# A change to a kernel

A Trainium2 kernel in raw Bass. Each change is traced through the code before it is run; then its result is given, and at the end why.

## The inputs

From the reference program:

~~~python
kernel_name = 'mk_xattn_ffn_d4_seqx_r8_09b288'
~~~

The reference program's inputs, by name, type and shape:

~~~text
x: float32 [4, 256, 256]
ctx_1024: float32 [4, 512, 128]
mask_BxS2_bf1: bool [4, 512]
L0_xattn_Wq: float32 [256, 256]
L0_xattn_bq: float32 [256]
L0_xattn_Wk: float32 [128, 256]
L0_xattn_bk: float32 [256]
L0_xattn_Wv: float32 [128, 256]
L0_xattn_bv: float32 [256]
L0_xattn_Wkv_dca: float32 [128, 512]
L0_xattn_bkv_dca: float32 [512]
L0_xattn_qn_w: float32 [16]
L0_xattn_qn_b: float32 [16]
L0_xattn_kn_w: float32 [16]
L0_xattn_kn_b: float32 [16]
L0_xattn_kn_dca_w: float32 [16]
L0_xattn_kn_dca_b: float32 [16]
L0_xattn_Wo: float32 [256, 256]
L0_xattn_bo: float32 [256]
L0_ffn_w_gate: float32 [256, 1024]
L0_ffn_w_up: float32 [256, 1024]
L0_ffn_w_down: float32 [1024, 256]
L1_xattn_Wq: float32 [256, 2048]
L1_xattn_Wk: float32 [128, 2048]
L1_xattn_Wv: float32 [128, 2048]
L1_xattn_Wo: float32 [2048, 256]
L1_xattn_gq: float32 [128]
L1_xattn_gk: float32 [128]
L1_ffn_in_gamma: float32 [256]
L1_ffn_in_beta: float32 [256]
L1_ffn_agg_w: float32 [256, 256]
L1_ffn_agg_b: float32 [256]
L1_ffn_pn_gamma: float32 [256]
L1_ffn_pn_beta: float32 [256]
L1_ffn_d1_w: float32 [256, 1024]
L1_ffn_d1_b: float32 [1024]
L1_ffn_d2_w: float32 [1024, 256]
L1_ffn_d2_b: float32 [256]
L1_ffn_bc_w: float32 [256, 256]
L1_ffn_bc_b: float32 [256]
L1_ffn_gate_w: float32 [256, 256]
L1_ffn_gate_b: float32 [256]
L1_ffn_out_gamma: float32 [256]
L1_ffn_out_beta: float32 [256]
L2_xattn_Wq: float32 [256, 2048]
L2_xattn_Wk: float32 [128, 1024]
L2_xattn_Wv: float32 [128, 1024]
L2_xattn_Wo: float32 [2048, 256]
L2_ffn_gate_w: float32 [64, 256]
L2_ffn_experts_w1: float32 [64, 176, 256]
L2_ffn_experts_w2: float32 [64, 256, 176]
L2_ffn_shared_gate_up: float32 [704, 256]
L2_ffn_shared_down: float32 [256, 352]
L3_xattn_Wq: float32 [256, 2048]
L3_xattn_Wk: float32 [128, 1024]
L3_xattn_Wv: float32 [128, 1024]
L3_xattn_Wo: float32 [2048, 256]
L3_ffn_gate_w: float32 [256, 32]
L3_ffn_w_gate: float32 [32, 256, 96]
L3_ffn_w_up: float32 [32, 256, 96]
L3_ffn_w_down: float32 [32, 96, 256]
~~~

## The kernel

This version passes the check below. Parts that the changes do not touch are left out, as marked.

~~~python
from contextlib import ExitStack
import concourse.bass as bass
from concourse import mybir
from concourse.alu_op_type import AluOpType as ALU
ACT = mybir.ActivationFunctionType
AX_X = mybir.AxisListType.X
F32 = mybir.dt.float32
F32R = mybir.dt.float32r
BF16 = mybir.dt.bfloat16
U8 = mybir.dt.uint8
P = 128
BATCH = 4
TOKENS = 1024
TT = TOKENS // P
D = 256
DC = D // P
KEYS = 512
KT = KEYS // P
CW = 128
HEADS = 16
# ... lines 21 to 26 left out
def wait_for(engine, semaphore, count):
    if not isinstance(count, int) or count > 0:
        engine.wait_ge(semaphore, count)
class Stage:
# ... lines 31 to 38 left out
    def sbuf(self, name, shape, dtype=F32):
        return self.stack.enter_context(self.nc.sbuf_tensor(f"{self.name}_{name}", shape, dtype))
# ... lines 41 to 44 left out
    def sem(self, name):
        self.semaphores.append(self.nc.alloc_semaphore(name=f"{self.name}_{name}"))
        return self.semaphores[-1]
    def sems(self, *names):
        return [self.sem(n) for n in names]
    def block(self):
# ... lines 51 to 70 stand in the diff
        self.m, self.dram = m, dram
        self.ctx = st.sbuf("ctx", [P, BATCH * KT, CW])
        self.ctx_t = st.sbuf("ctx_t", [CW, BATCH * KEYS])
        self.loaded, self.high_done = st.sems("ctx_loaded", "ctx_high_done")
    def sync(self, sp):
        sp.dma_start(self.ctx[:], self.dram["ctx"].rearrange("(t p) c -> p t c", p=P)).then_inc(self.loaded, 16)
        sp.dma_start(self.ctx_t[:], self.dram["ctx_t"]).then_inc(self.loaded, 16)
    def piece(self, n):
        m, half = self.m, self.PIECES // 2
        at = slice(n % half * BANK, (n % half + 1) * BANK)
# ... lines 81 to 83 left out
    def keep_high(self, act, n):
        of, high, _ = self.piece(n)
        act.wait_ge(self.loaded, 32)
        act.copy(high, of).then_inc(self.high_done, 1)
    def keep_low(self, dve, n):
        of, high, low = self.piece(n)
        dve.wait_ge(self.high_done, n + 1)
        dve.tensor_tensor(low, of, high.bitcast(F32), ALU.subtract)
class Norm:
    EPS = 1e-5
    SETS = 2
    def __init__(self, st, m, banks, whole=False, parts=False, keep=False):
        self.m, self.banks, self.whole, self.parts, self.keep = m, banks, whole, parts, keep
# ... lines 97 to 102 left out
        (self.stats_done, self.moments_done, self.spread_done, self.rstd_done, self.xn_done, self.turned, self.high_done,
         self.low_done) = st.sems("norm_stats_done", "norm_moments_done", "norm_spread_done", "norm_rstd_done",
                                  "norm_xn_done", "norm_turned", "norm_high_done", "norm_low_done")
        self.kept = self.low_done if parts else self.high_done
    def ready(self, engine):
        engine.wait_ge(self.kept, TT)
# ... lines 109 to 146 left out
    def gpsimd(self, pool):
        for n in range(self.SETS):
            at = slice(self.set_of(n)[0], self.set_of(n)[-1] + 1)
            pool.wait_ge(self.spread_done, n + 1)
            pool.tensor_tensor(self.rstd[:, at], self.spread[:, at], self.m.minus_half[:, at], ALU.pow).then_inc(self.rstd_done, 1)
    def tensor(self, pe, use=None):
        def use_tile(t):
            if use and t >= 0:
                pe.wait_ge(self.high_done, t + 1)
                use(t)
        for t in range(TT):
            pe.wait_ge(self.xn_done, t + 1)
            wait_for(pe, self.kept, t - 1)
            for c in range(DC):
                last = pe.transpose(self.banks[t % 2][:, c * P:(c + 1) * P], self.xn[:, t % self.slots, c * P:(c + 1) * P],
                                    self.m.ident[:])
            last.then_inc(self.turned, 1)
            use_tile(t - 1)
        use_tile(TT - 1)
    def scalar(self, act, after=None):
# ... lines 167 to 174 left out
def rms_stage(nc, m, dram, name, weights):
    sets = HEADS * P // BANK
    per_set = HEADS // sets
    key_tiles = BATCH * KT
# ... lines 179 to 182 left out
    with Stage(nc, m, name) as st:
        wk = st.sbuf("wk", [CW, HEADS * P])
        wq = st.sbuf("wq", [P, DC, HEADS * P])
# ... lines 186 to 197 left out
        turn_bank = st.banks("turn", 2)
        unit_bank = st.banks("unit", 4)
        norm = Norm(st, m, turn_bank, parts=True)
# ... lines 201 to 203 left out
        def set_of(n, k, q):
            kind, g, _ = units[ends[n]]
            count = per_set * (key_tiles if kind == "k" else TT)
            return (k if kind == "k" else q)[:, g * count:(g + 1) * count]
        def sums_of(unit):
            kind, g, t = unit
# ... lines 210 to 212 left out
            def _(sp):
                sp.dma_start(wk[:], dram["wk_all"]).then_inc(k_loaded, 16)
                weights.sync_first(sp)
                for n in range(2):
                    sp.wait_ge(row_kept, n + 1)
                    sp.dma_start(dram["rms"].rearrange("h t p -> (h t) p")[n * P:(n + 1) * P], rms_row[:, n, :]).then_inc(stored, 16)
                sp.wait_ge(stored, 32)
# ... lines 220 to 272 left out
            def _(dve):
                norm.vector(dve)
                def invert(n):
                    dve.wait_ge(root_done, n + 1)
                    dve.reciprocal(set_of(n, k_rms, m.q_rms), set_of(n, k_root, q_root)).then_inc(rms_done, 1)
                for n, unit in enumerate(units):
                    dve.wait_ge(squared, n + 1)
                    dve.tensor_reduce(sums_of(unit), squares[:, n % 4, :].rearrange("p (h d) -> p h d", h=per_set), AX_X,
                                      ALU.add).then_inc(added, 1)
                    if n - 4 in ends:
                        invert(ends.index(n - 4))
                invert(len(ends) - 1)
            @block.gpsimd
            def _(pool):
                pool.memset(eps_columns[:, 0:1], RMS_EPS).then_inc(cleared, 1)
                pool.memset(eps_columns[:, 1:2], RMS_EPS * P).then_inc(cleared, 1)
                norm.gpsimd(pool)
                pool.wait_ge(high_done, 1)
                pool.tensor_tensor(wk_low[:], wk[:], wk_high[:].bitcast(F32), ALU.subtract).then_inc(low_done, 1)
                pool.wait_ge(high_done, 2)
                pool.tensor_tensor(wq_low[:], wq[:], wq_high[:].bitcast(F32), ALU.subtract).then_inc(low_done, 1)
class HeadWeights:
    def __init__(self, st, dram, qk_norm):
        self.dram, self.qk_norm = dram, qk_norm
        self.wq = st.sbuf("wq", [P, 2, D])
# ... lines 298 to 300 left out
        self.loaded = st.sems("w_loaded0", "w_loaded1")
# ... lines 302 to 304 left out
    def load(self, sp, h, g, slot):
        for to, of, n in ((self.wq, "wq", h), (self.wk, "wk", g), (self.wv_t, "wv_t", g), (self.wo, "wo", h)):
# ... lines 307 to 313 left out
class Products:
# ... lines 315 to 318 left out
        self.loaded, self.product_made, self.product_kept = st.sems("p_loaded", "p_product_made", "p_product_kept")
    def sync(self, sp):
        for to, of in self.given:
            sp.dma_start(to[:], of.rearrange("h p n -> p h n")).then_inc(self.loaded, 16)
    def tensor(self, pe, h):
        wq, wk, wv_t, wo = [to for to, _ in self.given]
        if h == 0:
            pe.wait_ge(self.loaded, 16 * len(self.given))
        wait_for(pe, self.product_kept, h + 1 - len(self.banks))
        bank = self.banks[h % len(self.banks)]
        for c in range(DC):
            pe.matmul(bank[:, c * P:(c + 1) * P], wq[:, h, c * P:(c + 1) * P], wk[:, h // 2, :], start=True, stop=True)
        pe.matmul(bank[:, D:2 * D], wv_t[:, h // 2, :], wo[:, h, :], start=True, stop=True).then_inc(self.product_made, 1)
# ... lines 332 to 334 left out
def heads_stage(nc, m, dram, name, qk_norm, made=False):
# ... lines 336 to 343 left out
    with Stage(nc, m, name) as st:
# ... lines 345 to 382 left out
        turn_bank = st.banks("turn", 2)
# ... lines 384 to 396 left out
        set_up, gained, q_scale_done, first_high, a_done = st.sems("set_up", "gained", "q_scale_done", "first_high", "a_done")
# ... lines 398 to 444 left out
        with st.block() as block:
# ... lines 446 to 550 left out
            def _(act):
                def prepare(piece, head):
                    h, turn, slot = head
                    high, _, whole = parts_of[piece]
# ... lines 555 to 595 left out
            def _(dve):
                def prepare(piece, head):
                    h, turn, slot = head
                    if is_head(h, 0):
                        high, low, _ = parts_of[piece]
# ... lines 601 to 614 left out
                def step(pair, k, head, after):
# ... lines 616 to 650 left out
                    if exists(pair, 3):
                        dve.wait_ge(o_high_done, pair - 2)
                        held, of = (k - 3) % 2, (k - 3) % BATCH
                        high = o_high[:, held, :].bitcast(F32)
# ... lines 655 to 674 left out
            def _(pool):
# ... lines 676 to 683 left out
                def prepare(piece, head):
                    h, turn, slot = head
                    if not is_head(h, 0):
                        if made and piece == "a":
                            own, done, count = own_a, a_done, h
                        else:
                            own, done, count = own_high, split_done, parted(h, piece) - n_split
                        high, low, whole = parts_of[piece]
# ... lines 692 to 704 left out
                        pool.tensor_copy(high[at], of).then_inc(own, 1)
                        pool.wait_ge(own, count)
                        if piece not in on_bank:
                            pool.tensor_tensor(second_woken[:], m.ones[:, 0:1], m.ones[:, 0:1], ALU.mult)
                        pool.tensor_tensor(low[at], of, high[at].bitcast(F32), ALU.subtract).then_inc(done, 1)
# ... lines 710 to 716 left out
                if qk_norm:
                    pool.wait_ge(set_up, 1)
# ... lines 719 to 723 left out
H0 = 16
GROUP = 2
GROUPS = HEADS // GROUP
V0 = 32
SHARES = 4
# ... lines 729 to 738 stand in the diff
        wkv_last = st.sbuf("wkv_last", [CW, 2 * D])
        bq = st.sbuf("bq", [P, D])
        bkv = st.sbuf("bkv", [P, 2, 2 * D])
        sums = st.sbuf("sums", [P, 2 * HEADS])
        gain = st.sbuf("gain", [P, 5, H0])
        offset = st.sbuf("offset", [P, 5, H0])
        ctx_t = st.sbuf("ctx_t", [CW, BATCH * KEYS])
        ctx_common = st.sbuf("ctx_common", [CW, BATCH, P])
        ctx_last = st.sbuf("ctx_last", [CW, BATCH, P])
        head = st.sbuf("head", [P, 4, rows, H0])
        squares = st.sbuf("squares", [P, 2, rows, H0])
        variance = st.sbuf("variance", [P, 2, rows])
        root = st.sbuf("root", [P, 2, rows])
        rstd = st.sbuf("rstd", [P, 2, rows])
        eps_column = st.sbuf("eps_column", [P, 1])
# ... lines 754 to 781 stand in the diff
                    sp.dma_start(to[0:common, 4, :], dram[k].partition_broadcast(common)).then_inc(loaded, 16)
# ... lines 783 to 811 stand in the diff
                    if s < steps:
                        act.wait_ge(head_done, s + 1)
                        wait_for(act, variance_done, s - 1)
                        act.activation(squares[:, s % 2, :, :], head[:, s % 4, :, :], ACT.Square).then_inc(squares_done, 1)
                    if s >= 3:
                        split(s - 3)
                    if s < steps:
                        act.wait_ge(variance_done, s + 1)
                        wait_for(act, rstd_done, s - 1)
                        act.activation(root[:, s % 2, :], variance[:, s % 2, :], ACT.Sqrt, bias=eps_column[:],
                                       scale=1.0 / H0).then_inc(root_done, 1)
                    if s >= 4:
                        keep(s - 4)
# ... lines 825 to 848 stand in the diff
                    pool.wait_ge(scaled, s + 1)
                    pool.tensor_tensor(rows_of, rows_of, of_tiles(gain), ALU.mult).then_inc(gained, 1)
                    pool.wait_ge(gained, s + 1)
# ... lines 852 to 892 stand in the diff
            @block.vector
            def _(dve):
                links = 0
                def link(instruction):
                    nonlocal links
# ... lines 898 to 903 stand in the diff
                dve.wait_ge(cleared, 5)
# ... lines 905 to 918 stand in the diff
                                      ALU.mult).then_inc(own, 1)
                links += 2
                dve.wait_ge(own, links)
                dve.memset(sums[:], 0.0).then_inc(centred_done, 1)
                def biased(s):
# ... lines 924 to 941 stand in the diff
                            if n < KT - 1:
                                last = dve.tensor_tensor(m.v0[:, n, of_batch, 0:H0], of, bias, ALU.add)
                                continue
                            for to, kind, part in ((m.v0[:, n, of_batch, 0:H0], is_common, 0),
                                                   (m.v0_last[:, of_batch, 0:H0], is_last, 1)):
                                last = dve.scalar_tensor_tensor(to, of, kind[:], bkv_kept[:, part, :].rearrange(
                                    "p (h d) -> p h d", h=HEADS), ALU.mult, ALU.add)
                        last.then_inc(v_done, 1)
                def added(s):
                    dve.wait_ge(squares_done, s + 1)
                    wait_for(dve, root_done, s - 1)
                    dve.tensor_reduce(variance[:, s % 2, :], squares[:, s % 2, :, :], AX_X, ALU.add).then_inc(variance_done, 1)
                def scale(s):
                    dve.wait_ge(root_done, s + 1)
                    dve.reciprocal(rstd[:, s % 2, :], root[:, s % 2, :]).then_inc(rstd_done, 1)
                    dve.wait_ge(rstd_done, s + 1)
                    h = head[:, s % 4, :, :]
                    dve.tensor_tensor(h, h, per_row(rstd[:, s % 2, :]), ALU.mult).then_inc(scaled, 1)
# ... lines 960 to 968 stand in the diff
                        wait_for(dve, low_done, s - 3)
                        biased(s)
                    if s < steps:
                        added(s)
                    if 1 <= s <= steps:
# ... lines 974 to 979 stand in the diff
    slots = 8
    width = SHARES * H0
    sixteens = KEYS // LAST_KEYS
    with Stage(nc, m, "l0a") as st:
        coarse = st.sbuf("coarse", [P, 2, GROUP, 2, sixteens])
        top = st.sbuf("top", [P, 2, GROUP, 2])
        shift = st.sbuf("shift", [P, 2, 2, P], F32R)
        prob_t = st.sbuf("prob_t", [P, slots, KT, 2 * P])
        o_parts = st.sbuf("o_parts", [P, 2, 2, 2 * P])
        inverse = st.sbuf("inverse", [P, 2, 4, 4])
        scaled = st.sbuf("scaled", [P, 2, 4, 4 * H0])
# ... lines 991 to 995 left out
        (cleared, scores_ready, coarse_done, top_done, shift_high, shift_set, shift_turned, q_shifted, turned_ready, exp_done,
         pv_ready, o_kept, o_turned, inverse_done, o_scaled, added) = st.sems(
# ... lines 998 to 1006 left out
        steps = range(groups + 6)
        with st.block() as block:
            @block.sync
            def _(sp):
                output.load(sp)
                m.issue_repack(sp)
            @block.tensor
            def _(pe):
# ... lines 1015 to 1019 left out
                def turned_scores(g, u):
# ... lines 1021 to 1024 left out
                    for key in range(2):
                        first = (2 * half + key) * P
# ... lines 1027 to 1073 left out
            def _(act):
                for i in steps:
                    g = i - 2
                    for u in range(4):
                        if is_group(g):
                            j, half = u % 2, u // 2
                            if u == 0:
                                wait_for(act, pv_ready, g // 2 - 1)
                            act.wait_ge(turned_ready, 4 * g + u + 1)
                            act.activation(prob_t[:, (2 * g + j) % slots, 2 * half:2 * half + 2, :],
                                           turned_bank[u % 2][:].rearrange("p (n t) -> p n t", n=2), ACT.Exp,
                                           scale=scale).then_inc(exp_done, 1)
                        quad = quad_at(i, 4)
                        if u == 2 and quad is not None:
                            act.wait_ge(pv_ready, quad + 1)
                            wait_for(act, o_turned, quad - 1)
                            act.copy(o_parts[:, quad % 2, :, :], o_bank[:].rearrange("p (n t) -> p n t", n=2)
                                     ).then_inc(o_kept, 1)
# ... lines 1092 to 1154 left out
class OutputWeights:
    def __init__(self, st, m, dram):
        self.dram = dram
# ... lines 1158 to 1160 left out
    def load(self, sp):
        for quad in range(HEADS // 4):
            for h in range(4):
                first = (quad % 2 * 4 + h) * H0
# ... lines 1165 to 1167 left out
def small_output_stage(st, m, output):
    turn_bank = st.banks("turn", 4)
    y_bank = st.banks("y", 4)
    o_t = st.sbuf("o_t", [P, 4, DC, P])
    turned, kept, y_ready, x_added, biased = st.sems("turned", "kept", "y_ready", "x_added", "biased")
# ... lines 1173 to 1194 left out
        def _(act):
            for t in range(TT):
                act.wait_ge(turned, t + 1)
                wait_for(act, y_ready, t - 3)
                act.copy(o_t[:, t % 4, :, :], turn_bank[t % 4][:, 0:D].rearrange("p (c q) -> p c q", c=DC)).then_inc(kept, 1)
        @block.gpsimd
        def _(pool):
            pool.wait_ge(output.bo_loaded, 16)
            for t in range(TT):
                pool.tensor_tensor(m.x[:, t, :], m.x[:, t, :], output.bo[:], ALU.add).then_inc(biased, 1)
        @block.vector
        def _(dve):
            for t in range(TT):
                dve.wait_ge(biased, t + 1)
                dve.wait_ge(y_ready, t + 1)
                dve.tensor_tensor(m.x[:, t, :], m.x[:, t, :], y_bank[t % 4][:, 0:D], ALU.add).then_inc(x_added, 1)
# ... lines 1211 to 1215 left out
        st = stack.enter_context(Stage(nc, m, "l0o"))
# ... lines 1217 to 1243 left out
        kept = st.sbuf("kept", [P, 2, members, fours])
# ... lines 1245 to 1248 left out
        turn_bank = st.banks("turn", 2)
        y_bank = st.banks("y", 2)
        norm = Norm(st, m, turn_bank, parts=True)
# ... lines 1252 to 1266 left out
            def _(sp):
                sp.dma_start(wg[:], dram["w_gate"].rearrange("(c p) n -> p c n", p=P)).then_inc(gate_loaded, 16)
                sp.dma_start(wu[:], dram["w_up"].rearrange("(c p) n -> p c n", p=P)).then_inc(up_loaded, 16)
                rows_of = dram["w_down"].rearrange("(n p e) d -> e p n d", p=P, e=members)
                for e in range(members):
                    sp.dma_start(wd[:, 2 * e:2 * e + 2, :], rows_of[e]).then_inc(down_loaded, 16)
                context.sync(sp)
            @block.gpsimd
            def _(pool):
                norm.gpsimd(pool)
# ... lines 1277 to 1409 left out
def thought_stage(nc, m, dram, of_heads):
    eps = 1e-6
    chunks = HIDDEN1 // P
    B = BATCH
# ... lines 1414 to 1431 left out
        pick = st.sbuf("pick", [B, B, P])
# ... lines 1433 to 1445 left out
        parts = st.sbuf("parts", [P, D])
# ... lines 1447 to 1454 left out
        turn_bank, = st.banks("turn", 1)
# ... lines 1456 to 1462 left out
        norm = Norm(st, m, gate_bank, whole=True, keep=True)
# ... lines 1464 to 1499 left out
            def _(pool):
                pool.memset(rows_t[:], 0.0).then_inc(cleared, 1)
                pool.tensor_copy(to_group[:], m.ident[0:chunks, 0:chunks].rearrange("c (g i a) -> c i g a", g=groups, a=1).broadcast_to(
                    [chunks, span // P, groups, ROWS])).then_inc(cleared, 1)
                norm.gpsimd(pool)
                for n in range(2 + STEPS1):
                    pool.wait_ge(spread_done, n + 1)
                    pool.tensor_tensor(rstd[:], spread[:], m.minus_half[0:B, 0:1], ALU.pow).then_inc(rstd_done, 1)
                pool.wait_ge(said_kept, 2)
                for t in range(TT):
                    pool.wait_ge(gate_done, t + 1)
                    pool.tensor_tensor(gate[:, t, :], gate[:, t, :], said[:, t * B // TT, :], ALU.mult).then_inc(gated, 1)
                for n in range(2):
                    pool.wait_ge(out_spread_done, n + 1)
                    pool.tensor_tensor(out_rstd[:, half(n)], out_spread[:, half(n)], m.minus_half[:, half(n)],
                                       ALU.pow).then_inc(out_rstd_done, 1)
# ... lines 1516 to 1523 left out
                def project(w):
                    for c in range(DC):
                        last = pe.matmul(row_bank[0:B, 0:D], rows_t[:, c, 0:B], w[:, c, :], start=(c == 0), stop=(c == DC - 1))
                    last.then_inc(product_ready, 1)
# ... lines 1528 to 1614 left out
                def link(instruction):
                    nonlocal links
                    links += 1
                    instruction.then_inc(own, 1)
                    dve.wait_ge(own, links)
# ... lines 1620 to 1689 left out
        before = st.sbuf("before", [P, 2, P], BF16)
# ... lines 1691 to 1698 left out
        mask = st.sbuf("mask", [P, TT, experts])
# ... lines 1700 to 1703 left out
        turn_bank = st.banks("turn", 2)
        norm = Norm(st, m, turn_bank, whole=True, parts=True)
        shares = st.sbuf("shares", [experts, TOKENS])
        loaded, logits_ready, own, shifted, exp_done, masked, places_ready, shares_done, turned = st.sems(
            "loaded", "logits_ready", "own", "shifted", "exp_done", "masked", "places_ready", "shares_done", "turned")
# ... lines 1709 to 1714 left out
            def _(sp):
                sp.dma_start(gate_w[:], dram["gate_w"].rearrange("(c p) n -> p c n", p=P)).then_inc(loaded, 16)
                sp.dma_start(before_raw[:], dram["before"]).then_inc(loaded, 16)
                weights.sync_first(sp)
                sp.wait_ge(shares_copied, 2)
                sp.dma_start(dram["shares"][0:experts, :], shares[:]).then_inc(shares_stored, 16)
                sp.wait_ge(shares_stored, 16)
# ... lines 1722 to 1745 left out
            def _(act):
                norm.scalar(act)
                act.wait_ge(shifted, 1)
                act.activation(prob[:, :, 0:experts], logit[:], ACT.Exp).then_inc(exp_done, 1)
                weights.scalar_first(act)
            @block.gpsimd
            def _(pool):
                norm.gpsimd(pool)
                weights.gpsimd_first(pool)
# ... lines 1755 to 1758 left out
                def link(instruction):
                    nonlocal links
                    links += 1
                    instruction.then_inc(own, 1)
                    dve.wait_ge(own, links)
# ... lines 1764 to 1802 left out
class Grouped:
    EXPERTS, WIDTH, CHOSEN, SHARED = 64, 176, 6, 3
# ... lines 1805 to 1807 left out
    W_SLOTS, X_SLOTS, Y_SLOTS = 6, 6, 6
# ... lines 1809 to 1812 left out
def repack_grouped(nc, m, dram):
# ... lines 1814 to 1816 left out
    m.w_rows = nc.dram_tensor("w_rows", (of.EXPERTS, P, of.ROW), F32, kind="Internal").ap()
    m.repacked = nc.alloc_semaphore(name="repacked")
    to = m.w_rows[:, :, 0:DC * of.WIDTH].rearrange("(g e) p (c u) -> e c g p u", e=period, c=DC)
# ... lines 1820 to 1830 left out
        for e, first, tile, at, count in pieces:
# ... lines 1832 to 1846 left out
        for first in firsts:
# ... lines 1848 to 1862 left out
        before = st.sbuf("before", [P, 2, P], BF16)
# ... lines 1864 to 1871 left out
        mask = st.sbuf("mask", [P, TT, experts])
# ... lines 1873 to 1882 left out
        sums = st.sbuf("sums", [P, 2, experts // 2 + experts])
# ... lines 1884 to 1908 left out
        x_t = st.sbuf("x_t", [P, 2, D])
# ... lines 1910 to 1912 left out
        turn_bank = st.banks("turn", 2)
# ... lines 1914 to 1917 left out
        norm = Norm(st, m, turn_bank, whole=True, keep=True)
# ... lines 1919 to 1926 left out
        w_loaded = [st.sem(f"w_loaded{n}") for n in range(of.W_SLOTS)]
        x_loaded = [st.sem(f"x_loaded{n}") for n in range(of.X_SLOTS)]
# ... lines 1929 to 2133 left out
                def link(instruction):
                    nonlocal links
                    links += 1
                    instruction.then_inc(own, 1)
                    dve.wait_ge(own, links)
# ... lines 2139 to 2271 left out
class ExpertWeights:
    SLOTS = 4
# ... lines 2274 to 2276 left out
        self.dram, self.gated, self.shared, self.width = dram, gated, shared, width
        self.raw = st.sbuf("raw", [P, self.SLOTS, width])
        self.high = st.sbuf("high", [P, self.SLOTS, width], F32R)
        self.low = st.sbuf("low", [P, self.SLOTS, width], F32R)
        self.loaded = [st.sem(f"w_loaded{n}") for n in range(self.SLOTS)]
        self.high_done, self.low_done = st.sems("w_high_done", "w_low_done")
    def used(self, is_shared):
        return self.width if self.gated or is_shared else 2 * D
    def load(self, sp, j, slot, is_shared):
# ... lines 2286 to 2290 left out
    def keep_high(self, act, slot, turn, is_shared):
        n = self.used(is_shared)
        before = sum(1 for j in range(self.shared) if j % self.SLOTS == slot)
# ... lines 2294 to 2303 left out
        at = slice(0, self.used(is_shared))
# ... lines 2305 to 2315 left out
def mixture(nc, m, dram, name, experts, width, chosen, capacity, tiles, gated, shared, out=None):
# ... lines 2317 to 2319 left out
        experts_stage(st, m, dram["shares"], weights, width, tiles, gated, shared, out)
def experts_stage(st, m, shares, weights, width, tiles, gated, shared, out):
    halves = TOKENS // BANK
    slots = weights.SLOTS
    high, low = weights.high, weights.low
# ... lines 2325 to 2336 left out
     y_ready, act_kept, dve_kept, turned, x_added, stored) = st.sems(
# ... lines 2338 to 2359 left out
    with st.block() as block:
# ... lines 2361 to 2386 left out
        def _(pe):
# ... lines 2388 to 2394 left out
            def step(j, slot, turn, is_shared):
                first, final = isinstance(j, int) and j == 1, isinstance(j, int) and j == n_tiles
# ... lines 2397 to 2460 left out
        def _(pool):
            def step(j, slot, turn, is_shared):
                if exists(j, 0) and not (isinstance(j, int) and j < weights.FIRST):
                    weights.keep_low(pool, j, slot, is_shared)
            walk(pool, step)
# ... lines 2466 to 2499 left out
class Memory:
    def __init__(self, nc, stack):
        def sbuf(name, shape, dtype=F32):
            return stack.enter_context(nc.sbuf_tensor(name, shape, dtype))
        self.nc = nc
        self.banks = [stack.enter_context(nc.psum_tensor(f"bank{n}", [P, BANK], F32)) for n in range(8)]
        self.used_semaphores = []
        self.x = sbuf("x", [P, TT, D])
        self.ident = sbuf("ident", [P, P])
        self.ones = sbuf("ones", [P, 2])
        self.minus_half = sbuf("minus_half", [P, HEADS])
    def sbuf(self, stack, name, shape, dtype=F32):
        return stack.enter_context(self.nc.sbuf_tensor(name, shape, dtype))
# ... lines 2513 to 2517 left out
    def tokens(self, stack, name, whole, parts, keep, rms):
# ... lines 2519 to 2525 left out
        if rms:
            self.q_rms = self.sbuf(stack, name + "_q_rms", [P, HEADS * TT])
    def small_heads(self, stack):
        self.q0_t = self.sbuf(stack, "q0_t", [P, BATCH * GROUPS, 2 * P], F32R)
        self.k0_t = self.sbuf(stack, "k0_t", [P, BATCH * GROUPS, KEYS], F32R)
        self.v0 = self.sbuf(stack, "v0", [P, KT, BATCH * HEADS, H0 + 1])
        self.v0_last = self.sbuf(stack, "v0_last", [P, BATCH * HEADS, H0 + 1])
    def small_out(self, stack):
        self.o0 = self.sbuf(stack, "o0", [P, TT, D])
CAPACITY3 = 2 * (TOKENS * 8 // 32)
# ... lines 2536 to 2546 stand in the diff
                for stage, *arguments in stages:
                    stage(nc, m, *arguments)
        m.issue_repack = repack_grouped(nc, m, of("l2f_"))
        m.issue_fill = fill_slots(nc, m, dram["x"])
        normed("l0n", (small_attention, of("l0a_")), parts=False)
        m.context(stack)
        normed("l0g", (sparse_ffn_stage, of("l0f_")), whole=False)
        normed("l1n", (heads_stage, of("l1a_"), "l1a", True), whole=False, rms=True)
# ... lines 2555 to 2561 left out
def layouts(i):
# ... lines 2563 to 2573 left out
    ctx = i["ctx_1024"].reshape(BATCH * KEYS, CW)
# ... lines 2575 to 2615 left out
def kernel(**inputs):
# ... lines 2617 to 2621 left out
    dram = {n: nc.dram_tensor(f"in_{n}", v.shape, mybir.dt.from_np(v.dtype), kind="ExternalInput").ap() for n, v in arrays.items()}
    dram["rms"] = nc.dram_tensor("rms", (HEADS, BATCH * KT, P), F32, kind="Internal").ap()
# ... lines 2624 to 2627 left out
~~~

## The check

Each version is built for the chip and then run in the instruction-level simulator with its race detector on. The run must end, and the outputs must be finite and agree with the reference within bounds. A version can fail by a data race, a semaphore race, a deadlock, NaN or inf, wrong values, a read of memory that it has not written, or a refusal by the build. The simulator fills memory that was never written with NaN and refuses most reads of bytes that still belong to an earlier tile.

## Change 1, to the kernel above

~~~diff
--- before.py
+++ after.py
@@ -51,20 +51,6 @@
         if self.m.used_semaphores:
             self.nc.clear_and_free_semaphores(self.m.used_semaphores)
         return self.nc.Block()
-def load_stage(nc, m, dram):
-    with Stage(nc, m, "load") as st:
-        loaded, set_up = st.sems("loaded", "set_up")
-        with st.block() as block:
-            @block.sync
-            def _(sp):
-                sp.dma_start(m.x[:], dram["x"].rearrange("(t p) d -> p t d", p=P)).then_inc(loaded, 16)
-                sp.dma_start(m.ident[:], dram["ident"]).then_inc(loaded, 16)
-                sp.wait_ge(loaded, 32)
-            @block.gpsimd
-            def _(pool):
-                pool.memset(m.minus_half[:], -0.5).then_inc(set_up, 1)
-                pool.memset(m.ones[:], 1.0).then_inc(set_up, 1)
-                pool.wait_ge(set_up, 2)
 class Context:
     PIECES = 2 * BATCH * KEYS // BANK
     def __init__(self, st, m, dram):
@@ -729,10 +715,12 @@
 LAST_KEYS = 16
 def small_project_stage(nc, m, dram):
     steps = (TT + BATCH * KT) // 2
-    query_steps = TT // 2
+    key_steps = BATCH * KT // 2
+    key_tiles = BATCH * KT
+    shared_from = steps - 3
     eps = 1e-6
     rows = 2 * HEADS
-    common, w_loads, gain_loads = P - LAST_KEYS, 7, 12
+    common, kv_loads, q_loads, gain_loads = P - LAST_KEYS, 5, 2, 12
     with Stage(nc, m, "l0p") as st:
         wq = st.sbuf("wq", [P, DC, D])
         wkv = st.sbuf("wkv", [CW, 2 * D])
@@ -754,28 +742,37 @@
         parts = st.sbuf("parts", [P, 2, rows, SHARES, H0], F32R)
         is_last = st.sbuf("is_last", [P, 1])
         is_common = st.sbuf("is_common", [P, 1])
-        minus = st.sbuf("minus", [P, 2, H0])
+        minus = st.sbuf("minus", [P, 3, H0])
         bkv_kept = st.sbuf("bkv_kept", [P, 2, D])
         project_bank = st.banks("project", 4)
         turn_bank = st.banks("turn", 4)
         norm = Norm(st, m, turn_bank[0:2], whole=True)
-        (w_loaded, loaded, ctx_loaded, own, centred_done, cleared, shares_set, projected, head_done, v_done, squares_done,
-         variance_done, root_done, rstd_done, scaled, gained, normed, high_done, low_done, turned, kept, kinds_set) = st.sems(
-            "w_loaded", "loaded", "ctx_loaded", "own", "centred_done", "cleared", "shares_set", "projected", "head_done",
+        (x_loaded, set_up, kv_loaded, q_loaded, loaded, ctx_loaded, own, centred_done, cleared, shares_set, projected, head_done, v_done, squares_done,
+         variance_done, root_done, rstd_done, scaled, gained, normed, high_done, low_done, turned, kept, shared_kept, kinds_set) = st.sems(
+            "x_loaded", "set_up", "kv_loaded", "q_loaded", "loaded", "ctx_loaded", "own", "centred_done", "cleared", "shares_set", "projected", "head_done",
             "v_done", "squares_done", "variance_done", "root_done", "rstd_done", "scaled", "gained", "normed",
-            "high_done", "low_done", "turned", "kept", "kinds_set")
+            "high_done", "low_done", "turned", "kept", "shared_kept", "kinds_set")
+        def kept_place(s, n):
+            to, per_batch, at = (m.k0_t, KT, 2 * s + n // 2) if s < key_steps else (m.q0_t, TT // BATCH, 2 * s + n // 2 - key_tiles)
+            b, tile = divmod(at, per_batch)
+            first = b * GROUPS + n % 2 * (GROUPS // 2)
+            return to[:, first:first + GROUPS // 2, tile * P:(tile + 1) * P]
+        def turned_group(n):
+            return turn_bank[n][:].rearrange("p (g q) -> p g q", g=GROUPS // 2)
+        def act_keeps(s):
+            return 4 if s < shared_from else 2
         def per_row(a):
             return a.rearrange("p (h a) -> p h a", a=1).broadcast_to([P, a.shape[-1], H0])
         with st.block() as block:
             @block.sync
             def _(sp):
-                sp.dma_start(wq[:], dram["wq"].rearrange("(c p) n -> p c n", p=P)).then_inc(w_loaded, 16)
-                sp.dma_start(wkv[:], dram["wkv"]).then_inc(w_loaded, 16)
-                sp.dma_start(wkv_last[:], dram["wkv_last"]).then_inc(w_loaded, 16)
-                sp.dma_start(bq[:], dram["bq"].partition_broadcast(P)).then_inc(w_loaded, 16)
-                sp.dma_start(bkv[:, 0, :], dram["bkv"].partition_broadcast(P)).then_inc(w_loaded, 16)
-                sp.dma_start(bkv[0:common, 1, :], dram["bkv"].partition_broadcast(common)).then_inc(w_loaded, 16)
-                sp.dma_start(bkv[common:P, 1, :], dram["bkv_last"].partition_broadcast(LAST_KEYS)).then_inc(w_loaded, 16)
+                sp.dma_start(wkv[:], dram["wkv"]).then_inc(kv_loaded, 16)
+                sp.dma_start(wkv_last[:], dram["wkv_last"]).then_inc(kv_loaded, 16)
+                sp.dma_start(bkv[:, 0, :], dram["bkv"].partition_broadcast(P)).then_inc(kv_loaded, 16)
+                sp.dma_start(bkv[0:common, 1, :], dram["bkv"].partition_broadcast(common)).then_inc(kv_loaded, 16)
+                sp.dma_start(bkv[common:P, 1, :], dram["bkv_last"].partition_broadcast(LAST_KEYS)).then_inc(kv_loaded, 16)
+                sp.dma_start(wq[:], dram["wq"].rearrange("(c p) n -> p c n", p=P)).then_inc(q_loaded, 16)
+                sp.dma_start(bq[:], dram["bq"].partition_broadcast(P)).then_inc(q_loaded, 16)
                 for to, q, k, last in ((gain, "qn_w", "kn_w", "kn_dca_w"), (offset, "qn_b", "kn_b", "kn_dca_b")):
                     for n, w in enumerate((q, q, k, k)):
                         sp.dma_start(to[:, n, :], dram[w].partition_broadcast(P)).then_inc(loaded, 16)
@@ -783,29 +780,24 @@
                     sp.dma_start(to[common:P, 4, :], dram[last].partition_broadcast(LAST_KEYS)).then_inc(loaded, 16)
             @block.scalar
             def _(act):
+                act.dma_start(m.x[:], dram["x"].rearrange("(t p) d -> p t d", p=P)).then_inc(x_loaded, 16)
                 act.dma_start(ctx_t[:], dram["ctx_t"]).then_inc(ctx_loaded, 16)
+                act.dma_start(m.ident[:], dram["ident"]).then_inc(x_loaded, 16)
                 norm.scalar(act)
                 def split(s):
-                    high = parts[:, s % 2, :, 0:2, :] if s < query_steps else parts[:, s % 2, :, 0:4:2, :]
+                    high = parts[:, s % 2, :, 0:4:2, :] if s < key_steps else parts[:, s % 2, :, 0:2, :]
                     act.wait_ge(normed, s + 1)
-                    wait_for(act, turned, s - 1)
-                    if s in (query_steps, query_steps + 1):
+                    wait_for(act, turned, 4 * (s - 1))
+                    if s % key_steps < 2:
                         for j in range(2):
-                            kind = minus[:, int(s % 2 and j), :].rearrange("p (h d) -> p h d", h=1)
+                            kind = minus[:, int(s % 2 and j) if s < key_steps else 2, :].rearrange("p (h d) -> p h d", h=1)
                             act.copy(parts[:, s % 2, j * HEADS:(j + 1) * HEADS, 3, :], kind.broadcast_to([P, HEADS, H0]))
                     act.copy(high, head[:, s % 4, :, :].rearrange("p h (a d) -> p h a d", a=1).broadcast_to(
                         [P, rows, 2, H0])).then_inc(high_done, 1)
                 def keep(s):
-                    act.wait_ge(turned, s + 1)
-                    for j in range(2):
-                        to, per_batch, at = ((m.q0_t, TT // BATCH, 2 * s + j) if s < query_steps else
-                                             (m.k0_t, KT, 2 * s + j - TT))
-                        b, n = divmod(at, per_batch)
-                        for half in range(2):
-                            first = b * GROUPS + half * (GROUPS // 2)
-                            last = act.copy(to[:, first:first + GROUPS // 2, n * P:(n + 1) * P],
-                                            turn_bank[2 * j + half][:].rearrange("p (g q) -> p g q", g=GROUPS // 2))
-                    last.then_inc(kept, 1)
+                    for n in range(act_keeps(s)):
+                        act.wait_ge(turned, 4 * s + n + 1)
+                        act.copy(kept_place(s, n), turned_group(n)).then_inc(kept, 1)
                 act.wait_ge(cleared, 5)
                 act.wait_ge(kinds_set, 3)
                 for s in range(steps + 3):
@@ -825,24 +817,27 @@
                 keep(steps - 1)
             @block.gpsimd
             def _(pool):
+                pool.memset(m.minus_half[:], -0.5).then_inc(set_up, 1)
+                pool.memset(m.ones[:], 1.0).then_inc(set_up, 1)
                 pool.memset(eps_column[:], eps).then_inc(cleared, 1)
                 pool.memset(ctx_common[:], 0.0).then_inc(cleared, 1)
                 pool.memset(ctx_last[:], 0.0).then_inc(cleared, 1)
                 pool.memset(minus[:], 0.0).then_inc(cleared, 1)
                 pool.memset(parts[:, :, :, 3, :].bitcast(F32), 0.0).then_inc(cleared, 1)
-                norm.gpsimd(pool)
                 pool.wait_ge(cleared, 5)
                 pool.wait_ge(ctx_loaded, 16)
                 last_tiles = ctx_t[:].rearrange("c (b n q) -> c b n q", b=BATCH, n=KT)[:, :, KT - 1, :]
                 pool.tensor_copy(ctx_common[:, :, 0:common], last_tiles[:, :, 0:common]).then_inc(shares_set, 1)
                 pool.tensor_copy(ctx_last[:, :, common:P], last_tiles[:, :, common:P]).then_inc(shares_set, 1)
+                pool.wait_ge(set_up, 2)
+                norm.gpsimd(pool)
                 pool.memset(m.v0[:, 0:KT - 1, :, H0], 1.0)
                 pool.wait_ge(kinds_set, 3)
                 for to, kind in ((m.v0[:, KT - 1, :, H0], is_common), (m.v0_last[:, :, H0], is_last)):
                     pool.tensor_copy(to, kind[:].broadcast_to([P, BATCH * HEADS]))
                 pool.wait_ge(loaded, 16 * gain_loads)
                 for s in range(steps):
-                    kind = 0 if s < query_steps else 2 + s % 2
+                    kind = 2 + s % 2 if s < key_steps else 0
                     rows_of = head[:, s % 4, :, :].rearrange("p (t h) d -> p t h d", t=2)
                     def of_tiles(a):
                         return a[:, kind:kind + 2, :].rearrange("p t (a d) -> p t a d", a=1).broadcast_to([P, 2, HEADS, H0])
@@ -852,41 +847,50 @@
                     pool.tensor_tensor(rows_of, rows_of, of_tiles(offset), ALU.add).then_inc(normed, 1)
             @block.tensor
             def _(pe):
-                norm.tensor(pe)
-                norm.ready(pe)
-                pe.wait_ge(centred_done, 1)
-                pe.wait_ge(shares_set, 2)
                 def project(s):
                     wait_for(pe, head_done, s - 1)
-                    if s - 2 >= query_steps:
-                        pe.wait_ge(v_done, s - 1 - query_steps)
+                    if 2 <= s < key_steps + 2:
+                        pe.wait_ge(v_done, s - 1)
+                    if s == key_steps:
+                        pe.wait_ge(centred_done, 2)
                     for j in range(2):
                         i, bank = 2 * s + j, project_bank[s % 2 * 2 + j]
-                        if i < TT:
+                        if i >= key_tiles:
                             for c in range(DC):
-                                last = pe.matmul(bank[:, 0:D], m.x_t[:, c, i * P:(i + 1) * P], wq[:, c, :],
+                                last = pe.matmul(bank[:, 0:D], m.x_t[:, c, (i - key_tiles) * P:(i - key_tiles + 1) * P], wq[:, c, :],
                                                  start=(c == 0), stop=(c == DC - 1))
-                        elif (i - TT) % KT == KT - 1:
-                            b = (i - TT) // KT
-                            pe.matmul(bank[:], ctx_common[:, b, :], wkv[:], start=True, stop=False)
-                            last = pe.matmul(bank[:], ctx_last[:, b, :], wkv_last[:], start=False, stop=True)
+                        elif i % KT == KT - 1:
+                            if i == KT - 1:
+                                pe.wait_ge(shares_set, 2)
+                            pe.matmul(bank[:], ctx_common[:, i // KT, :], wkv[:], start=True, stop=False)
+                            last = pe.matmul(bank[:], ctx_last[:, i // KT, :], wkv_last[:], start=False, stop=True)
                         else:
-                            last = pe.matmul(bank[:], ctx_t[:, (i - TT) * P:(i - TT + 1) * P], wkv[:], start=True, stop=True)
+                            last = pe.matmul(bank[:], ctx_t[:, i * P:(i + 1) * P], wkv[:], start=True, stop=True)
                     last.then_inc(projected, 1)
                 def turn(s):
                     pe.wait_ge(low_done, s + 1)
-                    wait_for(pe, kept, s)
                     heads = 2 * GROUPS // 4 * GROUP
                     for n in range(4):
+                        if s:
+                            if n < act_keeps(s - 1):
+                                pe.wait_ge(kept, sum(act_keeps(u) for u in range(s - 1)) + n + 1)
+                            else:
+                                pe.wait_ge(shared_kept, 2 * (s - 1 - shared_from) + n - 1)
                         for g in range(GROUPS // 2):
                             first = n * heads + g * GROUP
                             last = pe.transpose(turn_bank[n][:, g * P:(g + 1) * P],
                                                 parts[:, s % 2, first:first + GROUP, :, :].bitcast(F32).rearrange(
                                                     "p h a d -> p (h a d)"), m.ident[:])
-                    last.then_inc(turned, 1)
+                        last.then_inc(turned, 1)
+                pe.wait_ge(ctx_loaded, 16)
+                pe.wait_ge(centred_done, 1)
                 project(0)
+                project(1)
+                pe.wait_ge(x_loaded, 32)
+                norm.tensor(pe)
+                norm.ready(pe)
                 for s in range(steps + 3):
-                    if s + 1 < steps:
+                    if 1 <= s and s + 1 < steps:
                         project(s + 1)
                     if s >= 3:
                         turn(s - 3)
@@ -898,6 +902,16 @@
                     links += 1
                     instruction.then_inc(own, 1)
                     dve.wait_ge(own, links)
+                def centre(w):
+                    n = w.shape[1]
+                    link(dve.tensor_reduce(sums[:, 0:n], w, AX_X, ALU.add))
+                    link(dve.scalar_tensor_tensor(w, per_row(sums[:, 0:n]), -1.0 / H0, w, ALU.mult, ALU.add))
+                dve.wait_ge(kv_loaded, 16 * kv_loads)
+                for w in (wkv[:], wkv_last[:], bkv[:, 0, :], bkv[:, 1, :]):
+                    centre(w.rearrange("p (h a d) -> p h a d", h=HEADS, a=2)[:, :, 0, :])
+                dve.memset(sums[:], 0.0).then_inc(centred_done, 1)
+                dve.wait_ge(centred_done, 1)
+                dve.wait_ge(x_loaded, 32)
                 norm.vector(dve)
                 link(dve.tensor_reduce(is_last[:], m.ident[:, common:P], AX_X, ALU.add))
                 link(dve.tensor_scalar(is_common[:], is_last[:], -1.0, 1.0, ALU.mult, ALU.add))
@@ -905,14 +919,9 @@
                 dve.memset(minus[:, 0, 0:2], -1.0).then_inc(kinds_set, 1)
                 for at, kind in ((slice(0, 2), is_common), (slice(2, 4), is_last)):
                     dve.tensor_scalar(minus[:, 1, at], kind[:].broadcast_to([P, 2]), -1.0, None, ALU.mult).then_inc(kinds_set, 1)
-                dve.wait_ge(w_loaded, 16 * w_loads)
-                for w in [wq[:].rearrange("p c (h d) -> p (c h) d", d=H0), bq[:].rearrange("p (h d) -> p h d", d=H0)] + [
-                        w.rearrange("p (h a d) -> p h a d", h=HEADS, a=2)[:, :, 0, :]
-                        for w in (wkv[:], wkv_last[:], bkv[:, 0, :], bkv[:, 1, :])]:
-                    n = w.shape[1]
-                    link(dve.tensor_reduce(sums[:, 0:n], w, AX_X, ALU.add))
-                    last = dve.scalar_tensor_tensor(w, per_row(sums[:, 0:n]), -1.0 / H0, w, ALU.mult, ALU.add)
-                    link(last)
+                dve.wait_ge(q_loaded, 16 * q_loads)
+                centre(wq[:].rearrange("p c (h d) -> p (c h) d", d=H0))
+                centre(bq[:].rearrange("p (h d) -> p h d", d=H0))
                 for n, kind in enumerate((is_common, is_last)):
                     dve.tensor_scalar(bkv_kept[:, n, :].rearrange("p (h d) -> p h d", h=HEADS),
                                       bkv[:, 1, :].rearrange("p (h a d) -> p h a d", h=HEADS, a=2)[:, :, 1, :], kind[:], None,
@@ -924,18 +933,18 @@
                     for j in range(2):
                         i, bank = 2 * s + j, project_bank[s % 2 * 2 + j]
                         to = head[:, s % 4, j * HEADS:(j + 1) * HEADS, :]
-                        if i < TT:
+                        if i >= key_tiles:
                             last = dve.tensor_tensor(to, bank[:, 0:D].rearrange("p (h d) -> p h d", h=HEADS),
                                                      bq[:].rearrange("p (h d) -> p h d", h=HEADS), ALU.add)
                         else:
                             kinds = [a.rearrange("p (h a d) -> p h a d", h=HEADS, a=2)
-                                     for a in (bank[:], bkv[:, int((i - TT) % KT == KT - 1), :])]
+                                     for a in (bank[:], bkv[:, int(i % KT == KT - 1), :])]
                             last = dve.tensor_tensor(to, kinds[0][:, :, 0, :], kinds[1][:, :, 0, :], ALU.add)
                     last.then_inc(head_done, 1)
-                    if s >= query_steps:
+                    if s < key_steps:
                         for j in range(2):
                             i, bank = 2 * s + j, project_bank[s % 2 * 2 + j]
-                            b, n = divmod(i - TT, KT)
+                            b, n = divmod(i, KT)
                             of_batch = slice(b * HEADS, (b + 1) * HEADS)
                             of, bias = (a.rearrange("p (h a d) -> p h a d", h=HEADS, a=2)[:, :, 1, :]
                                         for a in (bank[:], bkv[:, 0, :]))
@@ -960,9 +969,13 @@
                 def split(s):
                     dve.wait_ge(high_done, s + 1)
                     of = parts[:, s % 2, :, :, :]
-                    low = 2 if s < query_steps else 1
+                    low = 1 if s < key_steps else 2
                     dve.tensor_tensor(of[:, :, low, :], head[:, s % 4, :, :], of[:, :, 0, :].bitcast(F32),
                                       ALU.subtract).then_inc(low_done, 1)
+                def keep(s):
+                    for n in range(act_keeps(s), 4):
+                        dve.wait_ge(turned, 4 * s + n + 1)
+                        dve.tensor_copy(kept_place(s, n), turned_group(n)).then_inc(shared_kept, 1)
                 for s in range(steps + 3):
                     if s < steps:
                         dve.wait_ge(projected, s + 1)
@@ -974,6 +987,9 @@
                         scale(s - 1)
                     if s >= 3:
                         split(s - 3)
+                    if s >= 4:
+                        keep(s - 4)
+                keep(steps - 1)
 def small_attention_stage(nc, m, output):
     scale = float(H0) ** -0.5
     groups, quads = BATCH * GROUPS, BATCH * GROUPS // 2
@@ -2536,11 +2552,10 @@
 def build(nc, dram):
     def of(prefix):
         return {k[len(prefix):]: v for k, v in dram.items() if k.startswith(prefix)} | {
-            k: dram[k] for k in ("mask", "rms", "before", "pick", "ctx", "ctx_t")} | {"shares": shares}
+            k: dram[k] for k in ("x", "ident", "mask", "rms", "before", "pick", "ctx", "ctx_t")} | {"shares": shares}
     shares = nc.dram_tensor("shares", (64, TOKENS), F32, kind="Internal").ap()
     with ExitStack() as stack:
         m = Memory(nc, stack)
-        load_stage(nc, m, dram)
         def normed(name, *stages, whole=True, parts=True, keep=False, rms=False):
             with ExitStack() as tokens:
                 m.tokens(tokens, name, whole, parts, keep, rms)
~~~

### Trace

1. Hunks in order.
   - `load_stage` goes, with its loads of `m.x` and `m.ident`, its memsets of `m.minus_half` and `m.ones`, and the waits `loaded >= 32` and `set_up >= 2`.
   - New constants: `key_steps`, `key_tiles`, `shared_from`, `kv_loads`, `q_loads`.
   - `minus` grows to three rows. There are new semaphores and three helpers.
   - SP loads the key and value weights first.
   - ACT loads x, ctx_t and ident. `split` and `keep` are re-indexed.
   - Pool sets constants and fills the context shares before its norm.
   - PE projects two steps before its norm. `turn` signals per bank.
   - DVE centres in two parts, `biased` is re-indexed, and a DVE `keep` is added.
   - `of` also passes `x` and `ident`.

2. Constants. `BATCH * KT` = 16, so `key_steps` = 8, `key_tiles` = 16, `steps` = 12, `shared_from` = 9. The semaphore tuple has 26 targets and 26 strings, in the same order. `kv_loads` = 5 matches wkv, wkv_last, bkv row 0 and the two pieces of bkv row 1. `q_loads` = 2 matches wq and bq. `minus` grows by 64 bytes per partition.

3. Who now covers the removed `loaded >= 32`?
   - x and ident both increment `x_loaded` by 16, and every reader waits for the full 32. The Trainium skill's DMA page warns about intermediate values when DMAs share a semaphore; 32 is the total, so it admits neither DMA unfinished.
   - PE has `pe.wait_ge(x_loaded, 32)` before `norm.tensor`, whose transposes read `m.ident`.
   - DVE has the same wait before `norm.vector` and before `m.ident[:, common:P]`.
   - ACT has no such wait before `norm.scalar(act)`, and that body is left out. If it only empties the turn banks, or scales after `rstd_done`, the chain DVE stats, Pool pow, ACT orders it. The semaphore names (stats, moments, spread) do not show a first read of x on ACT. This stays a small residue.

4. Who covers `set_up >= 2`? Pool writes minus_half and ones, and `pool.wait_ge(set_up, 2)` stands before `norm.gpsimd(pool)`, which reads `m.minus_half`. That wait orders the read after both memsets. No printed line in this stage reads `m.ones`; later stages follow the block's end.

5. Start-up order: can it lock?
   - DVE waits `kv_loaded >= 80`, runs four centres, and increments `centred_done` to 1. Beyond SP's loads, none of this depends on another engine.
   - Pool raises `cleared` to 5, waits `ctx_loaded >= 16`, and raises `shares_set` to 2, all before its norm.
   - PE waits ctx_loaded and centred_done 1. `project(0)` uses banks 0 and 1 with tiles 0 and 1. `project(1)` uses banks 2 and 3, and tile 3 waits `shares_set >= 2`, which Pool reaches without PE. Then PE enters norm.
   - Pool's norm waits on DVE's spread, and DVE has no wait on PE before it in the printed code.
   - `kinds_set` comes after `norm.vector`, and ACT waits for it only after `norm.scalar`. Pool waits for it after its own norm. No cycle appears.

6. Centring hazards on DVE. Each operation in `centre` goes through `link`, which waits on `own`, so reduce to scalar read and in-place write to next reduce are ordered. This matters because the skill's Vector page says the DRAIN after every DVE op does not make same-engine read-after-write safe. `sums` takes 16 columns for wkv and bkv and 32 for wq, and it has 32. The memset of `sums` is followed by `wait_ge(centred_done, 1)` before any later write of `sums`. The second memset gives 2. All increments come from DVE in order, so `>= 1` and `>= 2` are unambiguous.

7. `project` in the loop.
   - PE iteration 0 projects nothing; iteration 1 gives `project(2)`, which reuses banks 0 and 1 and waits head_done 1 and v_done 1. DVE gives both in `biased(0)`.
   - s = 8 waits head_done 7, v_done 7 and centred_done 2. The last was reached before DVE's loop.
   - s = 9 waits v_done 8, the final value.
   - s = 10 waits head_done 9 and no v_done; step 8 is a query and has no V reader.
   - s = 11 reads `m.x_t` tiles 6 and 7, covered by `norm.ready`. All 12 steps are projected once.

8. Are key and query layouts exchanged completely?
   - Keys take high in shares 0 and 2, low in 1. Queries take high in 0 and 1, low in 2. ACT and DVE agree.
   - Share 3: s = 0 and s = 1 write the minus kinds; s = 1, j = 1 uses row 1 for tile 3. Odd key steps always hold the last key tile second.
   - At s = 8 and 9, `s % key_steps < 2` holds and row 2, zeros, is copied, so queries do not inherit the -1 values. Row 2 is covered by `pool.memset(minus[:], 0.0)`.
   - Pool's `kind` is 2 or 3 for keys and 0 for queries. bkv row 1 is chosen by `i % KT == KT - 1`. Both match.

9. `parts` slot reuse. `split(2)` waits turned 4, which is all four banks of `turn(0)`. `split(8)` waits 28, the end of `turn(6)`, before it rewrites share 3 of slot 0. `split(11)` waits 40, the end of `turn(9)`. DVE's low write waits high_done, so it inherits that order.

10. Turn bank reuse, by counts.
    - `turn(0)` needs no keep; its banks 0 and 1 were used by norm and `norm.ready` waits until ACT emptied them.
    - `turn(1)`, bank 0 waits kept 1; bank 3 waits kept 4.
    - `turn(9)`: sum over u < 8 is 32, so waits are 33 to 36; ACT's `keep(8)` gives exactly these.
    - `turn(10)`: banks 0 and 1 wait kept 37 and 38; bank 2 waits shared_kept 2*0+1 = 1; bank 3 waits 2.
    - `turn(11)`: kept 39 and 40, shared_kept 3 and 4. All correct.
    - A read of bank n waits turned 4s+n+1, and PE matmuls complete in issue order. ACT reads only banks 0 and 1 while DVE reads 2 and 3, so no bank is shared at once.

11. Does DVE's new `keep` lock the tail? `keep(9)` runs in DVE iteration 13, after `split(10)`. It waits turned 39 and 40 from `turn(9)`, which needs low_done 10 (DVE iteration 12) and ACT's `keep(8)` (iteration 12). `turn(10)` then gets low_done 11 and shared_kept 1 and 2. In iteration 14, `split(11)` needs turned 40 through ACT, then `keep(10)`. `keep(11)` follows on both engines. No cycle.

12. `kept_place` addresses. s = 0, n = 3: k0_t, tile 1, groups 4 to 7. s = 7, n = 3: at = 15, batch 3, tile 3. s = 8: q0_t at 0. s = 11, n = 3: at = 7, batch 3, tile 1, groups 28 to 31, columns 128 to 255. All are inside `[P, 32, 2P]`. DVE's `tensor_copy` reads fp32 PSUM as [P, 4, 128] and writes a 4-byte SBUF tile, which is legal. The two engines' destinations are disjoint.

13. `of` supplies x and ident to the stage, provided the unprinted `small_attention` passes its dictionary on. That cannot be read here.

14. Weighing. No counted wait, slot or index fails. The riskiest new access is DVE's read of turn banks 2 and 3 from step 9, closed by `turned, 4 * s + n + 1` on one side and the shared_kept formula on the other. The remaining risk is the unseen Norm body on ACT. The forecast is a pass.

Verdict before the run: it passes the check (chance of passing: 86 in 100).

### Result

The version passed the check. It also gave the right result on a Trainium2 chip.

## Why change 1 passed

A near version failed with a data race:

~~~text
RaceCondition: Single-core race (core 0)
WRITE(l0p_parts) without proper synchronization with prior op READ(l0p_parts) which is PE instruction #205, but this WRITE is only synchronized with PE instructions through #204.
Prior Instruction I-648 :  PE Matmult wait:S[l0p_kept]>=35 out=[dt.float32@bank6_set:[[512, 128], [1, 128]]] in=[dt.float32@ident_set:[[128, 128], [1, 128]], dt.float32@l0p_parts_set+3072:[[4096, 128], [1, 128]]] start_tensor_calc=True stop_tensor_calc=True is_transpose=True tile_size=(128, 128) tile_position=(0, 0) 
[cut]
~~~

From that version to this one:

~~~diff
--- before.py
+++ after.py
@@ -788,5 +788,5 @@
                     high = parts[:, s % 2, :, 0:4:2, :] if s < key_steps else parts[:, s % 2, :, 0:2, :]
                     act.wait_ge(normed, s + 1)
-                    wait_for(act, turned, s - 1)
+                    wait_for(act, turned, 4 * (s - 1))
                     if s % key_steps < 2:
                         for j in range(2):
~~~

`turned` now rises once per turn bank, four times a step, so `split(s)` on ACT, which rewrites a slot of `parts`, must wait for all four of `turn(s - 2)`: `wait_for(act, turned, 4 * (s - 1))`.

The near version kept `s - 1`. For `split(2)` to `split(10)` that was covered by accident: ACT had already run `keep(s - 2)`, whose last wait is 4(s - 1) while `act_keeps` is 4. From step 9 (`shared_from` = 12 - 3) ACT keeps two banks only. Before `split(11)` its strongest wait is 38, in `keep(9)`; the banks 2 and 3 transposes of `turn(9)` need 39 and 40.

The message fits. `kept]>=35` is `turn(9)`, n = 2: 32 + 2 + 1. Offset 3072 is slot 1 (2048) plus head 16 (1024), the first transpose of that bank, PE #205; #204 ends bank 1. The message does not name the writer; it is likely ACT's copy in `split(11)`. With the factor 4, ACT waits for 40, and DVE's low write follows through `high_done`.

The rule that a write must be ordered behind an earlier engine's read comes from the message. The overview page also calls unsynced concurrent access a hazard. That one semaphore value covers the bank's earlier transposes rests on the TensorE page: matmuls complete in program order.

The trace in hindsight. Step 9 decided it: `split(11)` waits 40, "the end of `turn(9)`", the very value the near version lacked. Step 10's counts recompute: 33 to 36 for `turn(9)`, 37 and 38 with shared 1 and 2 for `turn(10)`, 39 and 40 with 3 and 4 for `turn(11)`. One sentence is false: step 12 puts all its addresses inside `[P, 32, 2P]`, but that is the shape of `q0_t` only. `k0_t` is `[P, 32, KEYS]`, and tile 3 at s = 7 takes columns 384 to 511, which that shape holds, so the conclusion stands. Step 14 ranked DVE's bank reads as the riskiest access; the near failure lay in the `parts` reuse, which step 9 had closed. Steps 3 and 13 rested on left-out lines: the Norm body on ACT, and how `small_attention` hands on its dictionary. The simulator pass settles that x and ident reach the stage and that its race detector saw no unordered read there; the chip run, reported separately, gave the right result.

To carry over. When a semaphore goes from one increment a step to one per bank, rescale every wait on it, buffer-reuse waits included, and check the steps where another engine takes over some of the waits that had covered a weak one.
